# Backward relational pass: moving part of the last-column row gathers from the Pool queue to row copies issued by SP and ACT into two side buffers

A Trainium2 kernel in raw Bass, reviewed for correctness before it was run.

## The reference

~~~python
import numpy as np
import jax
import jax.numpy as jnp
def _softmax(x, axis=-1):
    return jax.nn.softmax(x, axis=axis)
def _gelu(x):
    return jax.nn.gelu(x, approximate=True)
def _silu(x):
    return jax.nn.silu(x)
def _sigmoid(x):
    return jax.nn.sigmoid(x)
def _layernorm(x, axis=-1, eps=1e-05):
    m = jnp.mean(x, axis=axis, keepdims=True)
    v = jnp.var(x, axis=axis, keepdims=True)
    return (x - m) / jnp.sqrt(v + eps)
def _scatter_add(tgt, idx, src, axis=0):
    return tgt.at[idx].add(src)
def _segment_sum(src, seg, n):
    return jax.ops.segment_sum(src, seg, n)
kernel_name = 'mk_gnn_preln_d2_gnn_r16_192b42'
def setup_inputs(seed: int=0):
    np.random.seed(seed)
    _w = jnp.asarray
    def _rec_inputs():
        import jax
        import jax.numpy as jnp
        _gk = jax.random.key(seed)
        x = -0.0006008 + 1.001 * jax.random.normal(jax.random.fold_in(_gk, 1), (3125, 256), jnp.float32)
        src = jax.random.randint(jax.random.fold_in(_gk, 2), (100000,), 0, 3125, jnp.int32)
        dst = jnp.minimum((3125 * jax.random.uniform(jax.random.fold_in(_gk, 3), (100000,)) ** 2.0).astype(jnp.int32), 49999)
        _o = jnp.argsort(dst, stable=True)
        src = src[_o]
        dst = dst[_o]
        edge_attr_64 = 0.000312547 + 1.00004 * jax.random.normal(jax.random.fold_in(_gk, 12), (100000, 64), jnp.float32)
        edge_type_16 = jax.random.randint(jax.random.fold_in(_gk, 14), (100000,), 0, 16, jnp.int32)
        return (x, src, dst, edge_attr_64, edge_type_16)
    x, src, dst, edge_attr_64, edge_type_16 = _rec_inputs()
    def _L0_gnn_setup():
        import jax, jax.numpy as jnp
        import numpy as np
        N, E, H, DE = (625, 15625, 256, 64)
        EPS = 1e-05
        def _lin_init(k, fan_in, shape):
            s = 1.0 / np.sqrt(fan_in)
            return jax.random.uniform(k, shape, jnp.float32, -s, s)
        key = jax.random.key(seed)
        ks = jax.random.split(key, 12)
        x = jax.random.normal(ks[0], (N, H), jnp.float32)
        edge_index = jax.random.randint(ks[1], (2, E), 0, N)
        edge_attr = jax.random.normal(ks[2], (E, DE), jnp.float32)
        d_in = H + DE
        W1 = _lin_init(ks[3], d_in, (d_in, H))
        b1 = _lin_init(ks[4], d_in, (H,))
        W2 = _lin_init(ks[5], H, (H, H))
        b2 = _lin_init(ks[6], H, (H,))
        Wg = _lin_init(ks[7], d_in, (d_in, H))
        bg = _lin_init(ks[8], d_in, (H,))
        gamma = jnp.ones((H,), jnp.float32)
        beta = jnp.zeros((H,), jnp.float32)
        return {'x': x, 'edge_index': edge_index, 'edge_attr': edge_attr, 'W1': W1, 'b1': b1, 'W2': W2, 'b2': b2, 'Wg': Wg, 'bg': bg, 'gamma': gamma, 'beta': beta}
    _L0_gnn_all = _L0_gnn_setup()
    _L0_gnn_in = {k: v for k, v in _L0_gnn_all.items() if k in ('W1', 'b1', 'W2', 'b2', 'Wg', 'bg', 'gamma', 'beta')}
    del _L0_gnn_all
    def _L1_gnn_setup():
        import jax, jax.numpy as jnp
        import numpy as np
        from jax.ops import segment_sum
        N_NODES = 625
        N_EDGES = 10000
        IN_FEAT = 256
        OUT_FEAT = 256
        NUM_RELS = 16
        def _inv_degree(idx, n):
            deg = segment_sum(jnp.ones(idx.shape[0], dtype=jnp.float32), idx, num_segments=n)
            return jnp.where(deg > 0, 1.0 / deg, 0.0)
        def _typed_pass(feat, W, bias, src_idx, dst_idx, etypes, norm_per_edge, n):
            proj = jnp.einsum('ni,rio->rno', feat, W)
            m = proj[etypes, src_idx] + bias
            m = m * norm_per_edge[:, None]
            return segment_sum(m, dst_idx, num_segments=n)
        key = jax.random.key(seed)
        ks = jax.random.split(key, 8)
        feat = jax.random.normal(ks[0], (N_NODES, IN_FEAT), dtype=jnp.float32)
        Wf = jax.random.normal(ks[1], (NUM_RELS, IN_FEAT, OUT_FEAT), dtype=jnp.float32)
        Wb = jax.random.normal(ks[2], (NUM_RELS, IN_FEAT, OUT_FEAT), dtype=jnp.float32)
        loop_weight = jax.random.normal(ks[3], (IN_FEAT, OUT_FEAT), dtype=jnp.float32)
        forward_bias = jnp.zeros((OUT_FEAT,), dtype=jnp.float32)
        backward_bias = jnp.zeros((OUT_FEAT,), dtype=jnp.float32)
        self_bias = jnp.zeros((OUT_FEAT,), dtype=jnp.float32)
        src = jax.random.randint(ks[4], (N_EDGES,), 0, N_NODES, dtype=jnp.int32)
        dst = jax.random.randint(ks[5], (N_EDGES,), 0, N_NODES, dtype=jnp.int32)
        etypes = jax.random.randint(ks[6], (N_EDGES,), 0, NUM_RELS, dtype=jnp.int32)
        return {'feat': feat, 'Wf': Wf, 'Wb': Wb, 'loop_weight': loop_weight, 'forward_bias': forward_bias, 'backward_bias': backward_bias, 'self_bias': self_bias, 'src': src, 'dst': dst, 'etypes': etypes, 'use_dis_weight': 0, 'drop_out': 0}
    _L1_gnn_all = _L1_gnn_setup()
    _L1_gnn_in = {k: v for k, v in _L1_gnn_all.items() if k in ('Wf', 'Wb', 'loop_weight', 'forward_bias', 'backward_bias', 'self_bias')}
    del _L1_gnn_all
    return {'x': x, 'src': src, 'dst': dst, 'edge_attr_64': edge_attr_64, 'edge_type_16': edge_type_16, 'L0_gnn_W1': _L0_gnn_in['W1'], 'L0_gnn_b1': _L0_gnn_in['b1'], 'L0_gnn_W2': _L0_gnn_in['W2'], 'L0_gnn_b2': _L0_gnn_in['b2'], 'L0_gnn_Wg': _L0_gnn_in['Wg'], 'L0_gnn_bg': _L0_gnn_in['bg'], 'L0_gnn_gamma': _L0_gnn_in['gamma'], 'L0_gnn_beta': _L0_gnn_in['beta'], 'L1_gnn_Wf': _L1_gnn_in['Wf'], 'L1_gnn_Wb': _L1_gnn_in['Wb'], 'L1_gnn_loop_weight': _L1_gnn_in['loop_weight'], 'L1_gnn_forward_bias': _L1_gnn_in['forward_bias'], 'L1_gnn_backward_bias': _L1_gnn_in['backward_bias'], 'L1_gnn_self_bias': _L1_gnn_in['self_bias']}
def reference(x, src, dst, edge_attr_64, edge_type_16, L0_gnn_W1, L0_gnn_b1, L0_gnn_W2, L0_gnn_b2, L0_gnn_Wg, L0_gnn_bg, L0_gnn_gamma, L0_gnn_beta, L1_gnn_Wf, L1_gnn_Wb, L1_gnn_loop_weight, L1_gnn_forward_bias, L1_gnn_backward_bias, L1_gnn_self_bias):
    import jax
    import jax.numpy as jnp
    def _L0_gnn_ref(x, edge_index, edge_attr, W1, b1, W2, b2, Wg, bg, gamma, beta):
        import jax, jax.numpy as jnp
        import numpy as np
        N, E, H, DE = (625, 15625, 256, 64)
        EPS = 1e-05
        def _lin_init(k, fan_in, shape):
            s = 1.0 / np.sqrt(fan_in)
            return jax.random.uniform(k, shape, jnp.float32, -s, s)
        src, dst = (edge_index[0], edge_index[1])
        ei = jnp.concatenate([x[src], edge_attr], axis=-1)
        core = jnp.maximum(ei @ W1 + b1, 0.0) @ W2 + b2
        gate = jax.nn.sigmoid(ei @ Wg + bg)
        msg = gate * core
        agg = jax.ops.segment_sum(msg, dst, num_segments=x.shape[0])
        out = agg + x
        mu = jnp.mean(out, axis=-1, keepdims=True)
        var = jnp.var(out, axis=-1, keepdims=True)
        out = (out - mu) * jax.lax.rsqrt(var + EPS) * gamma + beta
        return out
    def _L1_gnn_ref(feat, Wf, Wb, loop_weight, forward_bias, backward_bias, self_bias, src, dst, etypes, use_dis_weight, drop_out):
        import jax, jax.numpy as jnp
        import numpy as np
        from jax.ops import segment_sum
        N_NODES = 625
        N_EDGES = 10000
        IN_FEAT = 256
        OUT_FEAT = 256
        NUM_RELS = 16
        def _inv_degree(idx, n):
            deg = segment_sum(jnp.ones(idx.shape[0], dtype=jnp.float32), idx, num_segments=n)
            return jnp.where(deg > 0, 1.0 / deg, 0.0)
        def _typed_pass(feat, W, bias, src_idx, dst_idx, etypes, norm_per_edge, n):
            proj = jnp.einsum('ni,rio->rno', feat, W)
            m = proj[etypes, src_idx] + bias
            m = m * norm_per_edge[:, None]
            return segment_sum(m, dst_idx, num_segments=n)
        n = feat.shape[0]
        norm_f = _inv_degree(dst, n)[dst]
        m_forward = _typed_pass(feat, Wf, forward_bias, src, dst, etypes, norm_f, n)
        norm_b = _inv_degree(src, n)[src]
        m_backward = _typed_pass(feat, Wb, backward_bias, dst, src, etypes, norm_b, n)
        s = feat @ loop_weight
        s = s + s + self_bias
        return s + m_forward + m_backward
    edge_index = jnp.stack([src, dst])
    h = jnp.maximum(_layernorm(x, axis=-1), 0.0)
    x = x + _L0_gnn_ref(h, edge_index, edge_attr_64, L0_gnn_W1, L0_gnn_b1, L0_gnn_W2, L0_gnn_b2, L0_gnn_Wg, L0_gnn_bg, L0_gnn_gamma, L0_gnn_beta)
    h = jnp.maximum(_layernorm(x, axis=-1), 0.0)
    x = x + _L1_gnn_ref(h, L1_gnn_Wf, L1_gnn_Wb, L1_gnn_loop_weight, L1_gnn_forward_bias, L1_gnn_backward_bias, L1_gnn_self_bias, src, dst, edge_type_16, 0, 0)
    return x
_drawn_inputs = setup_inputs
def setup_inputs(seed=0):
    import zlib
    import numpy as np
    out = dict(_drawn_inputs(seed))
    spreads = {'L0_gnn_gamma': (1.0, 0.2),
     'L0_gnn_beta': (0.0, 0.1),
     'L1_gnn_forward_bias': (0.0, 0.8),
     'L1_gnn_backward_bias': (0.0, 0.8),
     'L1_gnn_self_bias': (0.0, 0.8)}
    factors = {'L0_gnn_bg': 6.03}
    for name, (base, spread) in spreads.items():
        noise = np.random.default_rng([zlib.crc32(name.encode()), seed]).standard_normal(out[name].shape)
        drawn = base * np.exp(spread * noise) if base else spread * noise
        out[name] = jnp.asarray(drawn.astype(out[name].dtype))
    for name, factor in factors.items():
        out[name] = (out[name] * factor).astype(out[name].dtype)
    return out
~~~

## The kernel before

This version passed the check below.

Parts that the change does not touch are left out, as marked.

~~~python
import concourse.bass as bass
from concourse import mybir
from contextlib import ExitStack
F32 = mybir.dt.float32
F32R = mybir.dt.float32r
I32 = mybir.dt.int32
ALU = mybir.AluOpType
ACT = mybir.ActivationFunctionType
AX = mybir.AxisListType
RMAX = bass.bass_isa.ReduceOp.max
P = 128
NODES, H, DE, RELS = 3125, 256, 64, 16
EDGES = 100000
NB = -(-NODES // P)
NPAD = NB * P
LAST = NODES - (NB - 1) * P
J = 4
SE = J * P
ST = -(-EDGES // SE)
COLS = ST * J
HK = H // P
AW = H + 2
NQ = RELS
EPS = 1e-5
NW = 12
XA = 10
GB = 5
TS = 4
OB = 6
SI = COLS // 8
S1 = 12
T1 = 2 * SI + NQ // 2 + 1
S2 = SI // 4 + 1
T2 = T1 + 2 * SI + 4
RG = 4
RI = P // RG
RR = COLS // RG
RP = ST // RG
GS = 4
QS = 24
RS = 12
HS = 6
RF = 8
AHEAD = 3
assert ST == GS + QS * NQ // 2 and QS % GS == 0 and QS == NB - 1
assert ST % 2 == 0 and NQ % 2 == 0 and NB % 5 == 0 and (NB - 1) % OB == 0
assert ST % GS == 0 and COLS % RG == 0 and ST % RG == 0 and SI == S1 * (NQ // 2) + 2 == 2 * (S2 + QS)
assert (ST - GS) % RS == 0 and (ST - GS) % (2 * RF) == 0 and 2 * QS % RF == 0
def gnn_program(nc, x, dst_l, src_l, typ_l, ea_t, W1, b1, W2, b2, Wg, bg, gamma, beta,
                Wrel, Wl, fbias, bbias, sbias, out):
    ptab = nc.dram_tensor("ptab", (NPAD, 2 * H), F32, kind="Internal").ap()
    proj = [nc.dram_tensor(f"proj{d}", (RELS * NPAD, H), F32, kind="Internal").ap() for d in range(2)]
    sorted1 = nc.dram_tensor("sorted1", (P, COLS), F32, kind="Internal").ap()
    sorted2 = nc.dram_tensor("sorted2", (P, COLS), F32, kind="Internal").ap()
    ctx = ExitStack()
    with ctx:
        def sb(name, shape, dt=F32):
            return ctx.enter_context(nc.sbuf_tensor(name, shape, dt))
        def pb(name, shape):
            return ctx.enter_context(nc.psum_tensor(name, shape, F32))
        def sem(name):
            return ctx.enter_context(nc.semaphore(name))
        res = sb("res", [P, NB, H])
        acc = sb("acc", [P, NB, AW])
        stats = sb("stats", [P, NB, 6])
        mv = sb("mv", [P, NB, 2])
        rstd = sb("rstd", [P, NB])
# ... lines 68 to 113 left out
        src_blk = fa[:, 7232:7232 + COLS]
        wraw = fa[:, 8192:10240].rearrange("p (a k r f) -> p a k r f", a=2, k=HK, r=2)
        wred = fa[:, 6800:6800 + 2 * ST].rearrange("p (a s) -> p a s", a=2)
        ohf = onehot[:, :, :, :].rearrange("p a j n -> p a (j n)")
        wex = [t.rearrange("p (a s) -> p a s", a=2) for t in (ohf[0:1, 1, 0:2 * ST], fa[0:1, 7624:7624 + 2 * ST])]
        wall = [t.rearrange("p (a s) -> p a s", a=2) for t in (ohf[:, 2, 0:2 * ST], fa[:, 7232:7232 + 2 * ST])]
        hr = sb("hr", [P, 16896], F32R)
        uT = hr[:, 0:4096].rearrange("p (a c h k e) -> p a c h k e", a=2, c=2, h=2, k=HK)
        eas = hr[:, 4096:5120].rearrange("p (a c e) -> p a c e", a=2, c=2)
        HALVES = (slice(0, DE), slice(DE, 2 * DE))
        msg_all = hr[:, 5120:5120 + 4 * J * AW].rearrange("p (a c j f) -> p a c j f", a=2, c=2, j=J)
        msg_counts = hr[:, 5120:5120 + 4 * J * AW].bitcast(F32).rearrange("p (a c j f) -> p a c j f", a=2, c=2, j=J)[:, :, 0, :, H:AW]
        msg = msg_all[:, :, :, :, 0:H]
        onehot0 = hr[:, 9248:9248 + 3 * SE].rearrange("p (a j n) -> p a j n", a=3, j=J)
        hT = hr[:, 0:12800].rearrange("p (c k n) -> p c k n", c=2, k=HK)
        wsp = hr[:, 12800:16896].rearrange("p (a c k f) -> p a c k f", a=2, c=2, k=HK)
        wtops = hr[:, 12800:14848].rearrange("p (c k f) -> p c k f", c=2, k=HK)
        hTt = hr[:, 14848:15872].rearrange("p (a c k n) -> p a c k n", a=2, c=2, k=HK)
        slot_iota, slot_base = srt[:, 0:P].bitcast(I32), srt[:, P:P + NB].bitcast(I32)
        raw2 = hr[:, 0:RS * J * AW].bitcast(F32).rearrange("p (a j f) -> p a j f", a=RS, j=J)
        onehot2 = [fa[:, c:c + 2 * SE].rearrange("p (j n) -> p j n", j=J) for c in (8192, 9216, 4224, 5248, 2064, 3096)]
        further_onehot = fa[:, 6272:6272 + SE].rearrange("p (j n) -> p j n", j=J)
        PARTS = ((1, 0), (0, 1), (0, 0))
        pu = pb("pu", [P, HK, SE])
        pg = pb("pg", [P, J, H])
        pc = pb("pc", [P, J, H])
        pa = pb("pa", [P, 2, SE])
        pslots = [pu[:, 0, :], pu[:, 1, :], pg[:, 0:2, :].rearrange("p j f -> p (j f)"),
                  pg[:, 2:4, :].rearrange("p j f -> p (j f)"), pc[:, 0:2, :].rearrange("p j f -> p (j f)")]
        pair_sums = [pu[:, :, :], pg[:, :, :].rearrange("p (a j) f -> p a (j f)", a=2), pa[:, :, :]]
        further_sums = pc[:, 0:2, :].rearrange("p j f -> p (j f)")
        iota_p, fbias_p = pc[:, 2, :], pc[:, 3, :]
        s_memset = sem("s_memset")
        s_x = [sem(f"s_xin{k}") for k in range(2)]
        s_wt = sem("s_wt")
# ... lines 149 to 185 left out
        s_plan = sem("s_plan")
        s_gath = [[sem(f"s_gath{k}_{h}") for h in range((2, RF, RS)[k])] for k in range(3)]
        s_back = sem("s_back")
        s_ea = [sem(f"s_ea{k}") for k in range(2)]
# ... lines 190 to 192 left out
        s_gsum = sem("s_gsum")
        s_gate = sem("s_gate")
        s_core = sem("s_core")
        s_msg = sem("s_msg")
        s_mhi = sem("s_mhi")
        s_mlo = sem("s_mlo")
        s_oh = [sem(f"s_oh{k}") for k in range(3)]
        s_agg = [sem(f"s_agg{k}") for k in range(3)]
        s_add = [sem(f"s_add{k}") for k in range(3)]
        s_xoh = [sem(f"s_xoh{k}") for k in range(3)]
        s_xadd = [sem(f"s_xadd{k}") for k in range(3)]
        s_ones = sem("s_ones")
        s_xagg = [sem(f"s_xagg{k}") for k in range(3)]
        s_self = sem("s_self")
        s_sb = sem("s_sb")
        s_selfadd = sem("s_selfadd")
        s_zero = [sem(f"s_zero{k}") for k in range(2)]
        s_wrel = [sem(f"s_wrel{k}") for k in range(2)]
        s_proj = sem("s_proj")
        s_pev = [sem(f"s_pev{k}") for k in range(5)]
        s_pst = [sem(f"s_pst{k}") for k in range(5)]
        s_g1 = [sem(f"s_g1_{k}") for k in range(2)]
        s_mean = sem("s_mean")
        s_scale = sem("s_scale")
        s_scaled = sem("s_scaled")
# ... lines 218 to 221 left out
        def past(s, n):
            return not isinstance(s, int) or s >= n
        def group(g):
            return range(GB * g, GB * (g + 1))
        def turned(k, b):
            bank = (pa[:, 0, 0:H], pa[:, 1, 0:H], pc[:, 2, :])[b % (3 if k else 2)]
            return bank.rearrange("p (k n) -> p k n", k=HK)
        def evacuate(eng, copy, q, b):
            n = b % 5
            eng.wait_ge(s_proj, NB * q + b + 1)
            if b >= 5:
                eng.wait_ge(s_pst[n], 16 * (5 * q + b // 5))
            elif past(q, 1):
                eng.wait_ge(s_pst[n], 16 * 5 * q)
            copy(pstage[n].rearrange("p r f -> p (r f)"), pslots[n]).then_inc(s_pev[n], 1)
        def supertiles(eng):
            yield 0, 0, 0
            yield 1, 1, 0
            with eng.Fori(0, ST // 2 - 1) as i:
                yield 2 * i + 2, 0, i + 1
                yield 2 * i + 3, 1, i + 1
        def windows_of(eng, k, s, n):
            _, words = nc.values_load_multi_w_load_instructions(
                win[k][0:1, bass.ds(s, n)], engines=(eng.engine,), min_val=0, max_val=(1 << 24) - 1,
                skip_runtime_bounds_check_because="the program packs them")
            return [(bounded(eng, w & 31), bounded(eng, (w >> 5) & 31), (w >> 10) & 0x3FFF) for w in words]
        def bounded(eng, v):
            return eng.snap(nc.s_assert_within(v, 0, NB - 1, skip_runtime_bounds_check_because="they are blocks' numbers"))
        def quads(eng):
            for n in range(GS):
                yield n, n, 0
            with eng.Fori(1, ST // GS) as i:
                for n in range(GS):
                    yield GS * i + n, n, i
        @block.sync
        def _(sp):
            for c, (b0, b1_) in enumerate(((0, XA), (XA, NB - 1))):
                sp.dma_start(res[:, b0:b1_, :], x[b0 * P:b1_ * P, :].rearrange("(b p) f -> p b f", p=P)).then_inc(s_x[c], 16)
            sp.wait_ge(s_xzero, 1)
            sp.dma_start(res[0:LAST, NB - 1, :], x[(NB - 1) * P:NODES, :]).then_inc(s_xlast, 16)
            for t, a in ((gamma_b, gamma), (beta_b, beta), (sbias_b, sbias), (fbias_b, fbias)):
# ... lines 263 to 268 left out
            for s, par, pair in supertiles(sp):
                if past(s, 2):
                    sp.wait_ge(s_eal, s - 1)
                sp.dma_start(ea[:, par, :], ea_t[bass.ds(s, 1), :, :].rearrange("o d e -> (o d) e")).then_inc(s_ea[par], 16)
            wv = Wrel.rearrange("(q r) (k p) f -> q p k r f", r=2, p=P)
            pv = [proj[d].rearrange("(q r b p) f -> q p b r f", r=2, b=NB, p=P) for d in range(2)]
            def load_weights(q, par):
                for kk in range(HK):
                    sp.dma_start(wraw[:, par, kk, :, :],
                                 wv[bass.ds(q, 1), :, kk, :, :].rearrange("q p r f -> (q p) r f")).then_inc(s_wrel[par], 16)
            def store_projections(q, d):
                for b in range(NB):
                    n = b % 5
                    sp.wait_ge(s_pev[n], 5 * q + b // 5 + 1)
                    sp.dma_start(pv[d][bass.ds(q - d * (NQ // 2), 1), :, b, :, :].rearrange("q p r f -> (q p) r f"),
                                 pstage[n]).then_inc(s_pst[n], 16)
            def relations(i, d, last=False):
                for u in range(2):
                    q = 2 * i + u
# ... lines 288 to 296 left out
            with sp.Fori(0, NQ // 4) as i:
                relations(i, 0)
            sp.wait_ge(s_sort, T1)
            sp.dma_start(sorted1, srt[:, :]).then_inc(s_out1, 16)
            sp.wait_ge(s_out1, 16)
            for g in range(RG):
                sp.dma_start(key[g * RI:(g + 1) * RI, :].rearrange("i (k r) -> i k r", r=RR),
                             sorted1.rearrange("(k i) (g r) -> g i k r", i=RI, r=RR)[g]).then_inc(s_in1, 16)
            with sp.Fori(NQ // 4, NQ // 4 + 2) as i:
                relations(i, 1)
            sp.wait_ge(s_sort, T2)
            sp.dma_start(sorted2, srt[:, :]).then_inc(s_out2, 16)
            sp.wait_ge(s_out2, 16)
            for g in range(RG):
                for q in range(P // RI):
                    sp.dma_start(key[q * RI:(q + 1) * RI, g * J * RP:(g + 1) * J * RP].rearrange("i (s j) -> i s j", j=J),
                                 sorted2.rearrange("(g i) (s q j) -> g q i s j", i=RI, q=P // RI, j=J)[g, q]).then_inc(s_back, 16)
            with sp.Fori(NQ // 4 + 2, NQ // 2 - 1) as i:
                relations(i, 1)
            relations(NQ // 2 - 1, 1, last=True)
            for n in range(5):
                sp.wait_ge(s_pst[n], 16 * 5 * NQ)
            for b in range(0, NB - 1, OB):
                sp.wait_ge(s_final, b + OB)
                sp.dma_start(out[b * P:(b + OB) * P, :].rearrange("(b p) f -> p b f", p=P), res[:, b:b + OB, :]).then_inc(s_out, 16)
            sp.wait_ge(s_final, NB)
            sp.dma_start(out[(NB - 1) * P:NODES, :], res[0:LAST, NB - 1, :]).then_inc(s_out, 16)
            sp.wait_ge(s_out, 16 * ((NB - 1) // OB + 1))
        @block.gpsimd
        def _(pool):
            nc.gpsimd.iota(slot_iota, pattern=[[1, P]], base=0, channel_multiplier=0)
            nc.gpsimd.iota(slot_base, pattern=[[P, NB]], base=0, channel_multiplier=0)
            nc.gpsimd.memset(ident[:, :], 0.0).then_inc(s_pool, 1)
            pool.wait_ge(s_pool, 1)
            nc.gpsimd.affine_select(out=ident[:, :], in_=ident[:, :], compare_op=ALU.not_equal, fill=1.0,
                                    base=0, pattern=[[-1, P]], channel_multiplier=1).then_inc(s_memset, 1)
            def reduce_windows(k):
                pool.wait_ge(s_wmm[k], 1)
                nc.gpsimd.partition_all_reduce(wall[k].rearrange("p a s -> p (a s)"),
                                               wred.rearrange("p a s -> p (a s)"), P, RMAX).then_inc(s_wall[k], 1)
            for k in range(3):
                for c, more in ((s_xoh[k], 0), (s_xagg[k], 0), (s_xadd[k], 1)):
                    pool.sem_inc(c, NB + more)
            reduce_windows(0)
            for k in range(TS):
                pool.wait_ge(s_tabst[k], 16 * -(-(NB - k) // TS))
            pool.wait_ge(s_idx, 48)
            nc.gpsimd.tensor_copy(slot[:, 0:2, :].rearrange("p a j -> p (a j)"), src_t[:, 0:2 * J]).then_inc(s_plan, 1)
            pool.wait_ge(s_ready, 1)
            def gather_nodes(s, n):
                if past(s, 2):
                    pool.wait_ge(s_u, s - 1)
                    pool.wait_ge(s_gsum, s - 1)
                pool.wait_ge(s_plan, s if past(s, 2) else 1)
                pool.sem_inc(s_go, 1)
                for j in range(J):
                    if j == J // 2 and past(s, 3):
                        pool.wait_ge(s_msg, s - 2)
                        pool.sem_inc(s_go, 1)
                    pool.indirect_dma_start(pbuf[:, n % 2, j, :], None, ptab[:, :],
                                            bass.IndirectOffsetOnAxis(ap=slot[:, n, j:j + 1], axis=0)
                                            ).then_inc(s_gath[0][n % 2], 16)
                    if not isinstance(s, int) or s + 2 < ST:
                        of = s + 2 if isinstance(s, int) else pool.snap(nc.s_assert_within(s + 2, 0, ST - 1, skip_runtime_bounds_check_because="the last are left out"))
                        last = nc.gpsimd.tensor_copy(slot[:, (n + 2) % GS, j:j + 1], src_t[:, bass.ds(J * of + j, 1)])
                        if j == J - 1:
                            last.then_inc(s_plan, 1)
            for n in range(GS):
                gather_nodes(n, n)
            with pool.Fori(1, ST // GS - 1) as i:
                for n in range(GS):
                    gather_nodes(GS * i + n, n)
            for n in range(GS):
                gather_nodes(ST - GS + n, n)
            pool.wait_ge(s_zero[0], 1)
            def gather_rows(buffer, table, rows, s, landed):
                for j in range(J):
                    pool.indirect_dma_start(buffer[:, j, 0:H], None, table,
                                            bass.IndirectOffsetOnAxis(ap=rows[:, J * s + j:J * s + j + 1], axis=0)
                                            ).then_inc(landed, 16)
            for n in range(5):
                pool.wait_ge(s_pst[n], 16 * 5 * (NQ // 2))
            pool.wait_ge(s_sb, 1)
            for s in range(ST):
                if s >= RF:
                    pool.wait_ge(s_agg[1], s - RF + 2)
                if s == RF - 1:
                    pool.wait_ge(s_self, NB)
                gather_rows(gbuf[s % RF], proj[0][:, :], row_src, s, s_gath[1][s % RF])
            reduce_windows(1)
            for n in range(5):
                pool.wait_ge(s_pst[n], 16 * 5 * NQ)
            for s in range(ST):
                if s >= RS:
                    pool.wait_ge(s_agg[2], s - RS + 2)
                gather_rows(raw2[:, s % RS, :, :], proj[1][:, :], row_dst, s, s_gath[2][s % RS])
        @block.scalar
        def _(act):
            def sqrt_var(k, g, b0, b1_):
                act.wait_ge(s_var[k], g + 1)
                nc.scalar.activation(rstd[:, b0:b1_], mv[:, b0:b1_, 1], ACT.Sqrt, bias=eps_t[:, 0:1]).then_inc(s_std[k], 1)
            def normalise(k, b, src, func):
                if k == 0 and b in (0, XA):
                    act.wait_ge(s_norm[k], 1 + b // XA)
                elif k == 2 and b % GB == 0:
                    act.wait_ge(s_norm[k], b // GB + 1)
                nc.scalar.activation(acc[:, b, 0:H], src[:, b, 0:H], func, bias=nmr[:, b:b + 1],
                                     scale=rstd[:, b:b + 1]).then_inc(s_h[k], 1)
            for n, w in enumerate((W1, Wg)):
                act.dma_start(wtop[:, :, n * H:(n + 1) * H], w[0:H, :].rearrange("(k p) f -> p k f", p=P)).then_inc(s_wt, 16)
            for n, b in enumerate((b1, bg)):
                act.dma_start(brow[:, n * H:(n + 1) * H], b.to_broadcast([P, H])).then_inc(s_wt, 16)
            for t, a in ((dst_i, dst_l), (src_t, src_l), (typ_i, typ_l)):
                act.dma_start(t[:, :], a).then_inc(s_idx, 16)
            for n, w in enumerate((W1, Wg)):
                for h in range(2):
                    act.dma_start(wbraw[h * DE:(h + 1) * DE, n * H:(n + 1) * H], w[H:H + DE, :]).then_inc(s_w, 16)
# ... lines 414 to 469 left out
            def transposed_high(b):
                act.wait_ge(s_tr[1], b + 1)
                nc.scalar.copy(hT[:, 0, :, b * P:(b + 1) * P], turned(1, b)).then_inc(s_hhi, 1)
            def relations(i, next_i):
                for u in range(2):
                    if next_i is True or u == 0:
# ... lines 476 to 503 left out
            for b in range(NB):
                evacuate(act, nc.scalar.copy, 1, b)
            with act.Fori(1, NQ // 4) as i:
                relations(i, True)
            with act.Fori(NQ // 4, NQ // 2 - 1) as i:
                relations(i, True)
            relations(NQ // 2 - 1, False)
            act.wait_ge(s_scale, 1)
            for b in range(NB + 2):
                if b < NB:
                    if b >= 4:
                        act.wait_ge(s_mean, b - 3)
                    nc.scalar.activation(pslots[b % 4][:, 0:H], acc[:, b, 0:H], ACT.Copy, scale=inv[:, b:b + 1]).then_inc(s_scaled, 1)
                if b >= 2:
                    act.wait_ge(s_scaled, b - 1)
                    nc.scalar.copy(acc[:, b - 2, :], iota[:, 0:1].to_broadcast([P, AW])).then_inc(s_zero[1], 1)
        @block.tensor
        def _(pe):
            def transposes(k, b):
                pe.wait_ge(s_h[2 * k], b + 1)
                buffers = 3 if k else 2
                if b >= buffers:
                    pe.wait_ge(s_hT[k], b - buffers + 1)
                for kk in range(HK):
                    last = nc.tensor.transpose(turned(k, b)[:, kk, :], acc[:, b, kk * P:(kk + 1) * P], ident[:, :])
                last.then_inc(s_tr[k], 1)
            def table(b):
                pe.wait_ge(s_hT[0], b + 1)
                if b >= 2:
                    pe.wait_ge(s_tabc, b - 1)
                for n, (a, c) in enumerate(PARTS):
                    for kk in range(HK):
                        last = nc.tensor.matmul(pu[:, b % 2, :], hTt[:, b % 2, a, kk, :], wtops[:, c, kk, :],
                                                start=(n == kk == 0), stop=(n == 2 and kk == HK - 1))
                last.then_inc(s_tab, 1)
            def own(b):
# ... lines 540 to 561 left out
            def edge_products(s, par, pair):
# ... lines 563 to 578 left out
                if past(s, 2):
                    core_bias(s - 1)
                pe.wait_ge(s_gath[0][par], 16 * J * (pair + 1))
                for kk in range(HK):
                    for j in range(J):
# ... lines 584 to 587 left out
            def core(s, par):
# ... lines 589 to 595 left out
                last.then_inc(s_core, 1)
            def products(k, bank, at, parts):
                keys = onehot if k else onehot0
                todo = [(j, rows) for rows in parts for j in range(J)]
# ... lines 600 to 603 left out
                return last
            def sum_edges(k, s, par, rows, arrived, w):
                lo, hi, wx = w
                pe.wait_ge(s_oh[k], s + 1)
# ... lines 608 to 610 left out
                pe.wait_ge(s_xadd[k], wx + lo + 1)
                products(k, par, par, rows).then_inc(s_agg[k], 1)
            def sum_further(k, par, rows, w):
                lo, hi, wx = w
                with pe.If(hi > lo):
                    with pe.Fori(lo + 1, hi + 1) as b:
                        pe.wait_ge(s_xadd[k], wx + b)
                        pe.wait_ge(s_xoh[k], wx + b)
                        products(k, 1 - par, 2, rows).then_inc(s_xagg[k], 1)
            def counted(par):
                return [msg_all[:, par, 0, :, :], msg[:, par, 1, :, :]]
            def sum_messages(s, par, w):
                sum_edges(0, s, par, counted(par), (s_mlo, s + 1), w)
            def sum_messages_further(par, w):
                sum_further(0, par, counted(par), w)
            def sum_projections(k, s, n, rnd, w):
                sum_edges(k, s, n % 2, [gbuf[n]], (s_gath[k][n], 16 * J * (rnd + 1)), w)
                sum_further(k, n % 2, [gbuf[n]], w)
            def sum_backward(s, n, rnd, w):
                lo, hi, wx = w
                def products2(out, keys):
                    for j in range(J):
                        last = nc.tensor.matmul(out[:, 0:AW], keys[:, j, :], raw2[:, n, j, :], start=(j == 0), stop=(j == J - 1))
                    return last
                pe.wait_ge(s_oh[2], s + 1)
                pe.wait_ge(s_gath[2][n], 16 * J * (rnd + 1))
                if past(s, 3):
                    pe.wait_ge(s_add[2], s - 2)
                for c in range(2):
                    last = products2(pair_sums[n % 3][:, c, :], onehot2[n % HS][:, :, c * P:(c + 1) * P])
                last.then_inc(s_agg[2], 1)
                with pe.If(hi > lo + 1):
                    with pe.Fori(lo + 2, hi + 1) as b:
                        pe.wait_ge(s_xadd[2], wx + b)
                        pe.wait_ge(s_xoh[2], wx + b)
                        products2(further_sums, further_onehot).then_inc(s_xagg[2], 1)
            edge_products(0, 0, 0)
            edge_products(1, 1, 0)
            pe.wait_ge(s_split, 1)
            core_bias(0)
            core(0, 0)
            pe.wait_ge(s_win[0], 1)
            def l0_pair(i, first=False):
                w = ([None] if first else []) + windows_of(pe, 0, 2 * i - 3 + first, 3 - first)
                for u in range(2):
                    edge_products(2 * i + u, u, i)
# ... lines 657 to 704 left out
            for n, w in enumerate(windows_of(pe, 0, 0, GS)):
                sum_projections(1, n, n, 0, w)
            with pe.Fori(0, NQ // 4) as i:
                for u in range(2):
                    q = 2 * i + NQ // 2 + u
# ... lines 710 to 712 left out
                    for m in range(QS):
                        if m + AHEAD < NB:
                            project(q, u, m + AHEAD, 1)
                        t = QS * u + m
                        if m % GS == 0:
                            w = windows_of(pe, 0, 2 * QS * i + GS + t, GS)
                        sum_projections(1, 2 * QS * i + GS + t, (GS + t) % RF, 2 * QS // RF * i + (GS + t) // RF, w[m % GS])
            pe.wait_ge(s_win[1], 1)
            w4 = windows_of(pe, 1, 0, GS)
            pe.wait_ge(s_ones, 1)
            for n, w in enumerate(w4):
                sum_backward(n, n, 0, w)
            with pe.Fori(0, (ST - GS) // RS) as i:
                for m, w in enumerate(windows_of(pe, 1, RS * i + GS, RS)):
                    sum_backward(RS * i + GS + m, (GS + m) % RS, i + (GS + m) // RS, w)
        @block.vector
        def _(dve):
            n_link = [0]
            def link(ins):
                n_link[0] += 1
                ins.then_inc(s_dve, 1)
                dve.wait_ge(s_dve, n_link[0])
            def ln_statistics(k, src, b0, b1_):
                for b in range(b0, b1_):
                    last = nc.vector.bn_stats(stats[:, b, :], src[:, b, 0:H])
                link(last)
                for b in range(b0, b1_):
# ... lines 740 to 761 left out
            def window_extremes(k, blk):
                v = blk.rearrange("p (s j) -> p s j", j=J)
                nc.vector.tensor_reduce(wred[:, 0, :], v, AX.X, ALU.max)
                link(nc.vector.tensor_reduce(wred[:, 1, :], v, AX.X, ALU.min))
                nc.vector.tensor_scalar(wred[:, 1, :], wred[:, 1, :], -1.0, None, ALU.mult).then_inc(s_wmm[k], 1)
            def windows(k):
                dve.wait_ge(s_wall[k], 1)
# ... lines 769 to 778 left out
                nc.vector.scalar_tensor_tensor(out=win[k][:, :], in0=count, scalar=32.0, in1=first_neg,
                                               op0=ALU.mult, op1=ALU.subtract).then_inc(s_win[k], 1)
            nc.vector.memset(res[:, NB - 1, :], 0.0).then_inc(s_xzero, 1)
            nc.vector.memset(bias_k[:, :, :].bitcast(F32), 0.0)
# ... lines 783 to 785 left out
            def split(parts, raw):
                link(nc.vector.tensor_copy(parts[0], raw))
                nc.vector.tensor_tensor(parts[1], raw, parts[0], ALU.subtract)
            def split_row(parts, raw, row=0):
                link(nc.vector.tensor_copy(parts, raw))
                link(nc.vector.tensor_tensor(raw, raw, parts, ALU.subtract))
# ... lines 792 to 849 left out
            def add_gathered(s, par, pair):
                dve.wait_ge(s_g, s + 1)
                dve.wait_ge(s_gath[0][par], 16 * J * (pair + 1))
                if past(s, 2):
                    dve.wait_ge(s_mlo, s - 1)
# ... lines 855 to 858 left out
            def relu_low(s, par):
                dve.wait_ge(s_relu, s + 1)
                nc.vector.scalar_tensor_tensor(out=uT[:, par, 1, :, :, :].rearrange("p h k e -> p h (k e)"), in0=pu[:, :, :], scalar=0.0,
                                               in1=uT[:, par, 0, :, :, :].rearrange("p h k e -> p h (k e)"),
                                               op0=ALU.max, op1=ALU.subtract).then_inc(s_ulo, 1)
            def one_hot(k, s, par, keys, w):
                lo, hi, wx = w
                if past(s, 2):
                    dve.wait_ge(s_agg[k], s - 1)
                compare(k, par, lo, s, keys).then_inc(s_oh[k], 1)
            def compare(k, at, b, s, keys):
                return match_nodes((onehot0, onehot)[k][:, at, :, :], iota_p[:, 0:P] if k else iota[:, :], b, s, keys)
            def match_nodes(out, numbers, b, s, keys):
                _, _, width = out.shape
                return nc.vector.scalar_tensor_tensor(out=out, in0=numbers.unsqueeze(1).to_broadcast([P, J, width]), scalar=base[:, bass.ds(b, 1)],
# ... lines 874 to 879 left out
            def messages_low(s, par):
# ... lines 881 to 883 left out
                nc.vector.tensor_tensor(msg[:, par, 1, :, :], gate[:, par, :, :], msg[:, par, 0, :, :],
                                        ALU.subtract).then_inc(s_mlo, 1)
            def add_sums(k, s, par, keys, width, w):
                lo, hi, wx = w
                def add_block(b):
# ... lines 889 to 893 left out
                with dve.If(hi > lo):
                    compare(k, 2, bounded(dve, lo + 1), s, keys).then_inc(s_xoh[k], 1)
                dve.wait_ge(s_xadd[k], wx + lo + 1)
                if past(s, 1):
                    dve.wait_ge(s_add[k], s)
                dve.wait_ge(s_agg[k], s + 1)
                t = acc[:, bass.ds(lo, 1), 0:width].rearrange("p o f -> p (o f)")
                nc.vector.tensor_tensor(t, t, pa[:, par, 0:width], ALU.add).then_inc(s_add[k], 1)
                with dve.If(hi > lo):
                    with dve.If(hi > lo + 1):
                        with dve.Fori(lo + 2, hi + 1) as b:
                            add_block(b - 1)
                            compare(k, 2, b, s, keys).then_inc(s_xoh[k], 1)
                    add_block(hi)
            def compare2(s, n, w):
                lo, hi, wx = w
                if past(s, HS):
                    dve.wait_ge(s_agg[2], s - HS + 1)
                match_nodes(onehot2[n], iota_p, lo, s, src_f).then_inc(s_oh[2], 1)
            def add2(s, n, w):
# ... lines 914 to 916 left out
                if past(s, 1):
                    dve.wait_ge(s_add[2], s)
                dve.wait_ge(s_agg[2], s + 1)
                t = acc[:, bass.ds(first, 2), :]
                nc.vector.tensor_tensor(t, t, pair_sums[n % 3][:, :, 0:AW], ALU.add).then_inc(s_add[2], 1)
                with dve.If(hi > lo + 1):
                    with dve.Fori(lo + 2, hi + 1) as b:
# ... lines 924 to 927 left out
                        t = acc[:, bass.ds(b, 1), :].rearrange("p o f -> p (o f)")
                        nc.vector.tensor_tensor(t, t, further_sums[:, 0:AW], ALU.add).then_inc(s_xadd[2], 1)
            def add_first(s, par, w):
                lo, hi, wx = w
                dve.wait_ge(s_xadd[0], wx + lo + 1)
                if past(s, 1):
                    dve.wait_ge(s_add[0], s)
                dve.wait_ge(s_agg[0], s + 1)
                t = acc[:, bass.ds(lo, 1), 0:AW].rearrange("p o f -> p (o f)")
                nc.vector.tensor_tensor(t, t, pa[:, par, 0:AW], ALU.add).then_inc(s_add[0], 1)
                with dve.If(hi > lo):
                    compare(0, 2, bounded(dve, lo + 1), s, dst_f).then_inc(s_xoh[0], 1)
            def add_further(s, par, w):
                lo, hi, wx = w
                def add_block(b):
# ... lines 943 to 945 left out
                    t = acc[:, bass.ds(b, 1), 0:AW].rearrange("p o f -> p (o f)")
                    nc.vector.tensor_tensor(t, t, pa[:, 1 - par, 0:AW], ALU.add).then_inc(s_xadd[0], 1)
                with dve.If(hi > lo):
                    with dve.If(hi > lo + 1):
# ... lines 950 to 964 left out
            edge_keys()
            dve.wait_ge(s_win[0], 1)
            add_gathered(0, 0, 0)
            relu_low(0, 0)
# ... lines 969 to 1065 left out
            def keep_sorted(before, it, n):
                if not isinstance(it, int):
                    it = dve.snap(nc.s_assert_within(it, 0, SI - n, skip_runtime_bounds_check_because="the callers see to it"))
                dve.wait_ge(s_sort, before)
                nc.vector.tensor_copy(srt[:, bass.ds(8 * it, 8 * n)], tops[:, 0:8 * n]).then_inc(s_sort, 1)
            def sort_relation(q):
                before = (2 * S1 + 1) * q
# ... lines 1073 to 1149 left out
            windows(1)
            dve.wait_ge(s_win[1], 1)
            for n in range(5):
                dve.wait_ge(s_pst[n], 16 * 5 * NQ)
            for n, w2 in enumerate(windows_of(dve, 1, 0, 2)):
                compare2(n, n, w2)
            add_sums(1, ST - 1, 1, dst_f, H, w)
            dve.wait_ge(s_xadd[1], w[2] + w[1] + 1)
            dve.wait_ge(s_add[1], ST)
            nc.vector.memset(ones_c[:, :], 1.0).then_inc(s_scale, 1)
            for b in range(NB + 2):
                if b < NB:
                    forward_bias(b).then_inc(s_fterm, 1)
                if b >= 2:
                    dve.wait_ge(s_fterm, b - 1)
                    dve.wait_ge(s_scaled, b - 1)
                    nc.vector.tensor_tensor(res[:, b - 2, :], pslots[(b - 2) % 4][:, 0:H], res[:, b - 2, :], ALU.add).then_inc(s_mean, 1)
            dve.wait_ge(s_mean, NB)
            nc.vector.memset(raw2[:, :, :, H:AW], 1.0).then_inc(s_ones, 1)
            dve.wait_ge(s_zero[1], NB)
            def backward(s0, n0, w, ahead):
                for m in range(len(w)):
                    if m + 4 < len(w):
                        compare2(s0 + m + 4, (n0 + m + 4) % HS, w[m + 4])
                    if m < len(w) - ahead:
                        add2(s0 + m, (n0 + m) % HS, w[m])
            for n, w2 in enumerate(windows_of(dve, 1, 2, 2)):
                compare2(n + 2, n + 2, w2)
            backward(0, 0, windows_of(dve, 1, 0, 2 * GS), GS)
            with dve.Fori(0, (ST - GS) // HS - 1) as i:
                backward(HS * i + GS, GS, windows_of(dve, 1, HS * i + GS, HS + GS), GS)
            w = windows_of(dve, 1, ST - HS, HS)
# ... lines 1182 to 1186 left out
_INS = ['x', 'dst_l', 'src_l', 'typ_l', 'ea_t', 'W1', 'b1', 'W2', 'b2', 'Wg', 'bg', 'gamma', 'beta',
        'Wrel', 'Wl', 'fbias', 'bbias', 'sbias']
def kernel(**inputs):
# ... lines 1190 to 1212 left out
    for name in _INS:
        a = np.ascontiguousarray(named[name])
        arrays["in_" + name] = a
        args.append(nc.dram_tensor("in_" + name, a.shape, mybir.dt.from_np(a.dtype), kind="ExternalInput").ap())
    args.append(nc.dram_tensor("out_0", (NODES, H), F32, kind="ExternalOutput").ap())
# ... lines 1218 to 1221 left out
~~~

## The change

The backward pass is bounded by Pool's indirect gathers. In two of every twelve supertiles (`SIDE = (2, 8)`) the fourth edge column is taken off Pool. Its rows go into dedicated buffers `side[0]` and `side[1]`, filled by plain one-row DMAs that SP and ACT issue, 64 partitions each. The row numbers reach those engines through a DRAM list, `side_rows`, and `values_load`. Pool fills the buffers itself for the first trip, and the matmul for that column reads `side[c]` instead of `raw2`.

~~~diff
--- before.py
+++ after.py
@@ -41,8 +41,10 @@
 RS = 12
 HS = 6
 RF = 8
 AHEAD = 3
+SIDE = (2, 8)
+SL = 8
 assert ST == GS + QS * NQ // 2 and QS % GS == 0 and QS == NB - 1
 assert ST % 2 == 0 and NQ % 2 == 0 and NB % 5 == 0 and (NB - 1) % OB == 0
 assert ST % GS == 0 and COLS % RG == 0 and ST % RG == 0 and SI == S1 * (NQ // 2) + 2 == 2 * (S2 + QS)
 assert (ST - GS) % RS == 0 and (ST - GS) % (2 * RF) == 0 and 2 * QS % RF == 0
@@ -51,8 +53,9 @@
     ptab = nc.dram_tensor("ptab", (NPAD, 2 * H), F32, kind="Internal").ap()
     proj = [nc.dram_tensor(f"proj{d}", (RELS * NPAD, H), F32, kind="Internal").ap() for d in range(2)]
     sorted1 = nc.dram_tensor("sorted1", (P, COLS), F32, kind="Internal").ap()
     sorted2 = nc.dram_tensor("sorted2", (P, COLS), F32, kind="Internal").ap()
+    side_rows = nc.dram_tensor("side_rows", (2, 2 * (ST - GS) // RS, P // 2), I32, kind="Internal").ap()
     ctx = ExitStack()
     with ctx:
         def sb(name, shape, dt=F32):
             return ctx.enter_context(nc.sbuf_tensor(name, shape, dt))
@@ -132,8 +135,10 @@
         slot_iota, slot_base = srt[:, 0:P].bitcast(I32), srt[:, P:P + NB].bitcast(I32)
         raw2 = hr[:, 0:RS * J * AW].bitcast(F32).rearrange("p (a j f) -> p a j f", a=RS, j=J)
         onehot2 = [fa[:, c:c + 2 * SE].rearrange("p (j n) -> p j n", j=J) for c in (8192, 9216, 4224, 5248, 2064, 3096)]
         further_onehot = fa[:, 6272:6272 + SE].rearrange("p (j n) -> p j n", j=J)
+        side = [fa[:, 6784 + n * AW:6784 + (n + 1) * AW] for n in range(2)]
+        side_list = [fa[32 * e:32 * e + 1, 0:(ST - GS) // RS * P].bitcast(I32) for e in range(2)]
         PARTS = ((1, 0), (0, 1), (0, 0))
         pu = pb("pu", [P, HK, SE])
         pg = pb("pg", [P, J, H])
         pc = pb("pc", [P, J, H])
@@ -201,8 +206,11 @@
         s_add = [sem(f"s_add{k}") for k in range(3)]
         s_xoh = [sem(f"s_xoh{k}") for k in range(3)]
         s_xadd = [sem(f"s_xadd{k}") for k in range(3)]
         s_ones = sem("s_ones")
+        s_side = [[sem(f"s_side{c}_{e}") for e in range(2)] for c in range(2)]
+        s_list = sem("s_list")
+        s_listed = [sem(f"s_listed{e}") for e in range(2)]
         s_xagg = [sem(f"s_xagg{k}") for k in range(3)]
         s_self = sem("s_self")
         s_sb = sem("s_sb")
         s_selfadd = sem("s_selfadd")
@@ -246,8 +254,24 @@
                 skip_runtime_bounds_check_because="the program packs them")
             return [(bounded(eng, w & 31), bounded(eng, (w >> 5) & 31), (w >> 10) & 0x3FFF) for w in words]
         def bounded(eng, v):
             return eng.snap(nc.s_assert_within(v, 0, NB - 1, skip_runtime_bounds_check_because="they are blocks' numbers"))
+        def side_column(i, c):
+            return J * (RS * i + GS + SIDE[c]) + J - 1
+        def fill_sides(eng, e):
+            eng.wait_ge(s_listed[e], 16)
+            for c in range(2):
+                eng.sem_inc(s_side[c][e], 1)
+            with eng.Fori(1, (ST - GS) // RS) as i:
+                for c in range(2):
+                    eng.wait_ge(s_agg[2], RS * i - RS + GS + SIDE[c] + 2)
+                    for t in range(P // 2 // SL):
+                        _, rows = nc.values_load_multi_w_load_instructions(
+                            side_list[e][:, bass.ds(P * i + P // 2 * c + SL * t, SL)], engines=(eng.engine,), min_val=0,
+                            max_val=RELS * NPAD - 1, skip_runtime_bounds_check_because="the program makes them from relations and nodes")
+                        for r, row in enumerate(rows):
+                            at = P // 2 * e + SL * t + r
+                            eng.dma_start(side[c][at:at + 1, 0:H], proj[1][bass.ds(row, 1), :]).then_inc(s_side[c][e], 16)
         def quads(eng):
             for n in range(GS):
                 yield n, n, 0
             with eng.Fori(1, ST // GS) as i:
@@ -315,8 +339,18 @@
                 relations(i, 1)
             relations(NQ // 2 - 1, 1, last=True)
             for n in range(5):
                 sp.wait_ge(s_pst[n], 16 * 5 * NQ)
+            sp.wait_ge(s_wmm[1], 1)
+            for e in range(2):
+                sp.dma_start(side_rows[e].rearrange("k r -> r k"),
+                             row_dst[P // 2 * e:P // 2 * (e + 1), bass.ds(side_column(0, 0), 2 * (ST - GS) // RS, J * RS // 2)],
+                             allow_slow_non_contiguous=True).then_inc(s_list, 16)
+            sp.wait_ge(s_list, 32)
+            sp.wait_ge(s_agg[1], ST)
+            for e in range(2):
+                sp.dma_start(side_list[e], side_rows[e:e + 1, :, :].rearrange("o k r -> o (k r)")).then_inc(s_listed[e], 16)
+            fill_sides(sp, 0)
             for b in range(0, NB - 1, OB):
                 sp.wait_ge(s_final, b + OB)
                 sp.dma_start(out[b * P:(b + OB) * P, :].rearrange("(b p) f -> p b f", p=P), res[:, b:b + OB, :]).then_inc(s_out, 16)
             sp.wait_ge(s_final, NB)
@@ -368,13 +402,15 @@
                     gather_nodes(GS * i + n, n)
             for n in range(GS):
                 gather_nodes(ST - GS + n, n)
             pool.wait_ge(s_zero[0], 1)
-            def gather_rows(buffer, table, rows, s, landed):
-                for j in range(J):
-                    pool.indirect_dma_start(buffer[:, j, 0:H], None, table,
-                                            bass.IndirectOffsetOnAxis(ap=rows[:, J * s + j:J * s + j + 1], axis=0)
-                                            ).then_inc(landed, 16)
+            def gather_row(buffer, table, rows, s, j, landed):
+                pool.indirect_dma_start(buffer[:, 0:H], None, table,
+                                        bass.IndirectOffsetOnAxis(ap=rows[:, J * s + j:J * s + j + 1], axis=0)
+                                        ).then_inc(landed, 16)
+            def gather_rows(buffer, table, rows, s, landed, columns=range(J)):
+                for j in columns:
+                    gather_row(buffer[:, j, :], table, rows, s, j, landed)
             for n in range(5):
                 pool.wait_ge(s_pst[n], 16 * 5 * (NQ // 2))
             pool.wait_ge(s_sb, 1)
             for s in range(ST):
@@ -388,9 +424,17 @@
                 pool.wait_ge(s_pst[n], 16 * 5 * NQ)
             for s in range(ST):
                 if s >= RS:
                     pool.wait_ge(s_agg[2], s - RS + 2)
-                gather_rows(raw2[:, s % RS, :, :], proj[1][:, :], row_dst, s, s_gath[2][s % RS])
+                i, m = (s - GS) // RS, (s - GS) % RS
+                if s >= GS and m in SIDE:
+                    if i == 0:
+                        pool.wait_ge(s_win[1], 1)
+                    gather_rows(raw2[:, s % RS, :, :], proj[1][:, :], row_dst, s, s_gath[2][s % RS], range(J - 1))
+                    if i == 0:
+                        gather_row(side[SIDE.index(m)], proj[1][:, :], row_dst, s, J - 1, s_gath[2][s % RS])
+                else:
+                    gather_rows(raw2[:, s % RS, :, :], proj[1][:, :], row_dst, s, s_gath[2][s % RS])
         @block.scalar
         def _(act):
             def sqrt_var(k, g, b0, b1_):
                 act.wait_ge(s_var[k], g + 1)
@@ -516,8 +560,9 @@
                     nc.scalar.activation(pslots[b % 4][:, 0:H], acc[:, b, 0:H], ACT.Copy, scale=inv[:, b:b + 1]).then_inc(s_scaled, 1)
                 if b >= 2:
                     act.wait_ge(s_scaled, b - 1)
                     nc.scalar.copy(acc[:, b - 2, :], iota[:, 0:1].to_broadcast([P, AW])).then_inc(s_zero[1], 1)
+            fill_sides(act, 1)
         @block.tensor
         def _(pe):
             def transposes(k, b):
                 pe.wait_ge(s_h[2 * k], b + 1)
@@ -625,16 +670,22 @@
                 sum_further(0, par, counted(par), w)
             def sum_projections(k, s, n, rnd, w):
                 sum_edges(k, s, n % 2, [gbuf[n]], (s_gath[k][n], 16 * J * (rnd + 1)), w)
                 sum_further(k, n % 2, [gbuf[n]], w)
-            def sum_backward(s, n, rnd, w):
+            def sum_backward(s, n, rnd, w, c=None, i=None):
                 lo, hi, wx = w
                 def products2(out, keys):
                     for j in range(J):
-                        last = nc.tensor.matmul(out[:, 0:AW], keys[:, j, :], raw2[:, n, j, :], start=(j == 0), stop=(j == J - 1))
+                        rows = raw2[:, n, j, :] if c is None or j < J - 1 else side[c]
+                        last = nc.tensor.matmul(out[:, 0:AW], keys[:, j, :], rows, start=(j == 0), stop=(j == J - 1))
                     return last
                 pe.wait_ge(s_oh[2], s + 1)
-                pe.wait_ge(s_gath[2][n], 16 * J * (rnd + 1))
+                if c is None:
+                    pe.wait_ge(s_gath[2][n], 16 * J * (rnd + 1))
+                else:
+                    pe.wait_ge(s_gath[2][n], 16 * (J - 1) * i + 16 * J * (1 + (GS + SIDE[c]) // RS))
+                    for e in range(2):
+                        pe.wait_ge(s_side[c][e], 16 * P // 2 * i + 1)
                 if past(s, 3):
                     pe.wait_ge(s_add[2], s - 2)
                 for c in range(2):
                     last = products2(pair_sums[n % 3][:, c, :], onehot2[n % HS][:, :, c * P:(c + 1) * P])
@@ -723,9 +774,9 @@
             for n, w in enumerate(w4):
                 sum_backward(n, n, 0, w)
             with pe.Fori(0, (ST - GS) // RS) as i:
                 for m, w in enumerate(windows_of(pe, 1, RS * i + GS, RS)):
-                    sum_backward(RS * i + GS + m, (GS + m) % RS, i + (GS + m) // RS, w)
+                    sum_backward(RS * i + GS + m, (GS + m) % RS, i + (GS + m) // RS, w, SIDE.index(m) if m in SIDE else None, i)
         @block.vector
         def _(dve):
             n_link = [0]
             def link(ins):
@@ -1164,8 +1215,10 @@
                     dve.wait_ge(s_fterm, b - 1)
                     dve.wait_ge(s_scaled, b - 1)
                     nc.vector.tensor_tensor(res[:, b - 2, :], pslots[(b - 2) % 4][:, 0:H], res[:, b - 2, :], ALU.add).then_inc(s_mean, 1)
             dve.wait_ge(s_mean, NB)
+            for t in side:
+                nc.vector.memset(t[:, H:AW], 1.0)
             nc.vector.memset(raw2[:, :, :, H:AW], 1.0).then_inc(s_ones, 1)
             dve.wait_ge(s_zero[1], NB)
             def backward(s0, n0, w, ahead):
                 for m in range(len(w)):
~~~

## The check

The check is the build for the chip, then a run in the instruction-level simulator with its race detector on. The run must end, and the outputs must be finite and agree with the reference within bounds. The ways it can end:

A. it passes
B. a data race: two accesses to the same memory (SBUF, PSUM or DRAM) that nothing orders, a PSUM bank conflict among them
C. a semaphore race: a wait that different increments can meet, or an increment or clear that is not ordered with a wait and can change what the wait sees
D. deadlock or hang: instructions wait on each other for ever, whether the build finds the cycle, the simulator stops, or the run times out
E. NaN or inf turns up in an output or on the way
F. wrong values: finite, but they differ from the reference by more than the check allows
G. a read of memory that was never written or still holds another tile's data, or an access out of bounds
H. the build refuses the kernel: no space, an operand or instruction that the hardware rules do not allow, or a check of the builder such as low-precision accumulation
I. the chip stops the program with an error

## The review, before the run

**Which operand the backward matmuls read (least trusted).** `sum_backward` gains a parameter `c=None`, and `products2` now picks its operand by `rows = raw2[:, n, j, :] if c is None or j < J - 1 else side[c]`. `products2` is a closure, so it reads `c` when it is called. The calls sit under the older loop `for c in range(2): last = products2(pair_sums[n % 3][:, c, :], ...)`, which rebinds that same local.

At the call `c` is therefore 0, then 1, and never None. Every supertile reads `side[0]` at `j == 3` for its first block and `side[1]` for its second. The further-block branch reads `side[1]`. The waits above the loop still see the real argument, so ordinary supertiles wait on `s_gath[2][n]` only and on nothing that guards `side`.

**Ordering of those reads, with numbers.**
- PE supertile 0 waits for `s_win[1]`, `s_ones`, `s_oh[2]` and `s_gath[2][0] >= 64`. It then reads `side[0]` and `side[1]`.
- Pool writes `side[0]` at s = 6 (i = 0, m = 2). Since 6 < RS, there is no `s_agg[2]` wait, only `s_win[1]`. That DMA signals `s_gath[2][6]`, which supertile 0 never waits for. The read and the write are unordered whichever comes first in time.
- Pool writes `side[1]` at s = 12 after `s_agg[2] >= 2`. That covers supertiles 0 and 1, the further-block products of supertile 1 apart, but supertile 2 onward also reads `side[1]`.
- For i = 1, `fill_sides` writes `side[0]` after `s_agg[2] >= 8`, yet supertiles 8 to 17 all read it.

The DMA page of the Trainium skill says data has landed only when the full completion count has arrived, and no such count is awaited here. If the detector were silent, the values would still be wrong: the fourth column of nearly every supertile would be multiplied by another supertile's rows or by leftover window data.

**Checked and sound as designed.**
- List columns: `side_column(0, 0)` = 27, step 24, count 32, last column 771 < 784. The order (trip, c) matches `P * i + P // 2 * c`.
- `s_gath[2]` counts: slot 6 expects 64 + 48i. Slot 0 expects 128 + 48i, because s = 0 also used it. Both match Pool's increments.
- `s_side[c][e]`: one increment of 1, then 64 DMAs of 16 per trip. The wait of 1024i + 1 matches, and the peak is 15361.
- Refill after intended use: the wait is RS(i-1) + GS + SIDE[c] + 2, one supertile after the intended reader. It would be safe if only that supertile read the buffer.
- `side` spans fa columns 6784 to 7300. It starts where `further_onehot` ends and overlays `wred` and part of `wall[1]`, both finished at `s_win[1]`, which Pool awaits before its first side gather.
- The count columns `H:AW` are set by DVE before the in-order memset that raises `s_ones`. The row DMAs write only `0:H`.
- `s_list` has two DMAs and waits for 32, the full total. Each `s_listed[e]` has a single DMA and waits for 16.
- `proj[1]`: SP waits for all `s_pst` before reading it. ACT inherits that through `s_listed[1]`.
- Deadlock: refills wait only on earlier supertiles, and Pool's new wait is on DVE's window work, which does not need Pool's backward gathers. No cycle.

**Less certain.** Columns 6784 to 6800 and 7192 to 7232 lie outside `wred` and `wall[1]`. If no hidden view of `fa` ever wrote them, the stray reads would also meet NaN. The two `side_list` rows reuse fa columns 0 to 2048, guarded by `s_agg[1] >= ST`; the earlier owner is not shown.

Chances: A 2%, B 80%, C 2%, D 2%, E 3%, F 6%, G 3%, H 2%, I 0%.

Forecast: B.

## The result

The version read memory that it had not written, or went out of bounds.

~~~text
RuntimeError: Attempt to read data for sbuf tensor fa (id: 36) accessed memory that's partially uninitialized
~~~

## The repair

A later version passed the same check. Against the failing version:

~~~diff
--- before.py
+++ after.py
@@ -665,32 +665,32 @@
             def counted(par):
                 return [msg_all[:, par, 0, :, :], msg[:, par, 1, :, :]]
             def sum_messages(s, par, w):
                 sum_edges(0, s, par, counted(par), (s_mlo, s + 1), w)
             def sum_messages_further(par, w):
                 sum_further(0, par, counted(par), w)
             def sum_projections(k, s, n, rnd, w):
                 sum_edges(k, s, n % 2, [gbuf[n]], (s_gath[k][n], 16 * J * (rnd + 1)), w)
                 sum_further(k, n % 2, [gbuf[n]], w)
-            def sum_backward(s, n, rnd, w, c=None, i=None):
+            def sum_backward(s, n, rnd, w, own=None, i=None):
                 lo, hi, wx = w
                 def products2(out, keys):
                     for j in range(J):
-                        rows = raw2[:, n, j, :] if c is None or j < J - 1 else side[c]
+                        rows = raw2[:, n, j, :] if own is None or j < J - 1 else side[own]
                         last = nc.tensor.matmul(out[:, 0:AW], keys[:, j, :], rows, start=(j == 0), stop=(j == J - 1))
                     return last
                 pe.wait_ge(s_oh[2], s + 1)
-                if c is None:
+                if own is None:
                     pe.wait_ge(s_gath[2][n], 16 * J * (rnd + 1))
                 else:
-                    pe.wait_ge(s_gath[2][n], 16 * (J - 1) * i + 16 * J * (1 + (GS + SIDE[c]) // RS))
+                    pe.wait_ge(s_gath[2][n], 16 * (J - 1) * i + 16 * J * (1 + (GS + SIDE[own]) // RS))
                     for e in range(2):
-                        pe.wait_ge(s_side[c][e], 16 * P // 2 * i + 1)
+                        pe.wait_ge(s_side[own][e], 16 * P // 2 * i + 1)
                 if past(s, 3):
                     pe.wait_ge(s_add[2], s - 2)
                 for c in range(2):
                     last = products2(pair_sums[n % 3][:, c, :], onehot2[n % HS][:, :, c * P:(c + 1) * P])
                 last.then_inc(s_agg[2], 1)
                 with pe.If(hi > lo + 1):
                     with pe.Fori(lo + 2, hi + 1) as b:
                         pe.wait_ge(s_xadd[2], wx + b)
                         pe.wait_ge(s_xoh[2], wx + b)
~~~

## Which parts matter

Each of these was run through the same check:

- the repair without its part at lines 678 to 678 (from `rows = raw2[:, n, j, :] if c is None or j < J - 1 else side[c]`) of the failing version: read memory that it had not written, or went out of bounds, as before

## Why

The fault is a Python name shared by two uses inside `sum_backward`. The change adds the parameter `c=None` and lets the nested `products2` choose its operand with `rows = raw2[:, n, j, :] if c is None or j < J - 1 else side[c]`. The same function already contained `for c in range(2):`, which rebinds that local and calls `products2(pair_sums[n % 3][:, c, :], ...)`. A nested function reads an enclosing variable when it is called, so `c` is 0 on the first call and 1 on the second. It is not None at any of these calls.

Every backward supertile therefore takes its last column (`j == 3`) from `side[0]` for its first block and from `side[1]` for its second. The further-block branch, after the loop, sees `c` left at 1. The waits stand above the loop and still test the argument, so an ordinary supertile waits for `s_gath[2][n]` and for nothing that guards `side`.

Supertile 0, called as `sum_backward(n, n, 0, w)`, can give the message. The first rows of `side[1]` come from Pool at s = 12 (m = 8). There Pool first executes `pool.wait_ge(s_agg[2], s - RS + 2)`, a wait for 2, which PE reaches only after supertile 0 and the main products of supertile 1. So supertile 0 must read `side[1]` before any row enters it.

With AW = 258, `side[1]` is fa columns 7042 to 7300. The visible earlier writers there are `wred` (6800 to 7192) and `wall[1]` (from 7232). DVE's memset also writes 7298 to 7300. Columns 7192 to 7232 are left with no visible writer. That fits "partially uninitialized" on tensor `fa`.

`side[0]` has a similar gap, 6784 to 6800. Pool fills that buffer at s = 6 with no `s_agg[2]` wait, so it may or may not have been filled by then.

The decisive line of the repair is the operand choice, now `own is None or j < J - 1 else side[own]`. `own` is not rebound, so ordinary supertiles read `raw2` again and a supertile in `SIDE` reads the buffer its waits guard. The run of the repair without that line failed as before, which settles it.

The signature and the two waits only follow the new name: they compute the same values as before, because `c` was still the argument there. They are needed for consistency, since `c` would otherwise be an unassigned local at those lines. Renaming the loop variable instead should do the same (not run).

This is a cure and not a silencing. The repaired version passed the same check, comparison with the reference included.

The evidence does not settle which columns or which of the two buffers raised the error. Nor does it show whether the race detector would have reported the unordered accesses had every byte been written.

## On a chip

By the code, yes: the last column of nearly every backward supertile would be multiplied by leftover bytes or another supertile's rows, and some of those reads have no order against the row copies. Nothing shown suggests that a chip would report it, so the likely result is wrong sums without an error.

## The review in hindsight

The review named the cause exactly: `c` rebound by the loop, read late by `products2`, with the waits still testing the argument. It chose B and gave G 3%.

The step that went wrong is the ranking. "The read and the write are unordered whichever comes first in time" was worked out for `side[0]`, and the race was taken to be what is reported first. For `side[1]` the review noted that Pool's first fill waits for `s_agg[2] >= 2`, "That covers supertiles 0 and 1", but did not turn this round. That wait orders the stray read of supertile 0 before the fill, so it is a certain read of an unfilled buffer and not a matter of timing.

It also computed the gaps "6784 to 6800 and 7192 to 7232", then put them under "Less certain" and spoke of NaN. Joining the two gives an early, certain read of columns with no visible writer, which should have put G near or above B. Lines left out could still have held a writer, so certainty was not available.

## What to carry to other kernels

When a parameter is added to a function that builds instructions, search the whole function for loops that rebind its name, and check at which moment nested functions read it. A wait and the access it guards can then see different values of one name.

When a stray read is found, work out whether the first write is ordered after it. If it is, look for bytes with no earlier writer, because the check may report the unwritten read before any race.
